# A change to a kernel

A Trainium2 kernel in raw Bass. Each change is traced through the code before it is run; then its result is given, and at the end why.

## The inputs

From the reference program:

~~~python
kernel_name = 'mk_adj_ffn_d1_adj_r2_5cd2df'
~~~

The reference program's inputs, by name, type and shape:

~~~text
x: float32 [8, 1024, 128]
adj: int32 [1024, 1024]
L0_gnn_Wq: float32 [128, 128]
L0_gnn_bq: float32 [128]
L0_gnn_Wk: float32 [128, 128]
L0_gnn_bk: float32 [128]
L0_gnn_Wv: float32 [128, 128]
L0_gnn_bv: float32 [128]
L0_gnn_Wo: float32 [128, 128]
L0_gnn_bo: float32 [128]
L0_gnn_gamma: float32 [128]
L0_gnn_beta: float32 [128]
L0_ffn_Wg: float32 [128, 8]
L0_ffn_bg: float32 [8]
L0_ffn_W1: float32 [8, 128, 256]
L0_ffn_b1: float32 [8, 256]
L0_ffn_W2: float32 [8, 256, 128]
L0_ffn_b2: float32 [8, 128]
~~~

## The kernel

This version passes the check below. Parts that the changes do not touch are left out, as marked.

~~~python
import collections
from contextlib import ExitStack
import numpy as np
import concourse.bass as bass
from concourse import mybir
F32 = mybir.dt.float32
BF16 = mybir.dt.bfloat16
I32 = mybir.dt.int32
U32 = mybir.dt.uint32
ALU = mybir.AluOpType
ACT = mybir.ActivationFunctionType
AXIS = mybir.AxisListType
P = 128
BATCH, SEQ, D = 8, 1024, 128
HEADS, DH = 4, 32
EXPERTS, HIDDEN = 8, 256
BLOCK = 512
TILES = BLOCK // P
TOKENS = BATCH * SEQ
BLOCKS = TOKENS // BLOCK
CHUNKS = SEQ // P
STEPS = BLOCKS * CHUNKS
SQUARES = BLOCK // DH
LN_EPS = 1e-5
SCORE_SCALE = 1.0 / float(np.sqrt(DH))
CLIP = 10.0 * float(np.sqrt(DH))
LAG = 2
E_RING = 3
PARTS = 12
PAIRS = [(a, b) for a in range(EXPERTS) for b in range(a + 1, EXPERTS)]
NP = len(PAIRS)
ROOM = TOKENS // P + 1
SPARE = NP * ROOM
ROW = 260
ID_AT = 2 * D
NOWHERE = 1 << 20
FFN_TILES = (TOKENS + NP * (P - 1)) // P
WAY_IN = HIDDEN + 2
WIDE = WAY_IN + HIDDEN
XT_RING, XN_RING, W_RING, H_RING, O_RING = 9, 3, 3, 3, 6
COPIED_ACT = 12
def sure(v):
    return (v + 1) * TILES - NP * (P - 1) // P
GROUPS = [(12, 0, sure(12)), (14, sure(12), sure(14)), (15, sure(14), FFN_TILES)]
REST = len(GROUPS) - 1
GROUP_OF = {at: g for g, (_, at, _) in enumerate(GROUPS)}
MASKED_AT = GROUPS[REST][1]
LONGEST = max(end - at for _, at, end in GROUPS)
SLOTS = FFN_TILES + 2
SPREAD = [0, 1, 4, 9, 15, 22, 32, 34]
SPAN = SPREAD[-1] + 1
LOWEST = -3.0e38
def code_of(a, b):
    return float(SPREAD[a] + SPREAD[b])
def need(eng, sem, value):
    if value > 0:
        eng.wait_ge(sem, value)
LATE = BLOCKS - 2
def is_block(u):
    return 0 <= u < BLOCKS
def done(u):
    return min(max(u + 1, 0), BLOCKS)
def graph_transformer_layer(nc, x, adjT, wqT, bq, wkT, bk, wvT, bv, woT, bo, gamma, beta,
                            wg, bg, w1, b1T, w2, b2, out):
    ctx = ExitStack()
    with ctx:
        def sb(name, shape, dt=F32):
            return ctx.enter_context(nc.sbuf_tensor(name, shape, dt))
        def sem(name):
            return ctx.enter_context(nc.semaphore(name))
        def sems(name, n):
            return [sem(f"{name}_{k}") for k in range(n)]
        def bank(name, shape):
            return ctx.enter_context(nc.psum_tensor(name, shape, F32))
        x_blocks = x.rearrange("b n d -> (b n) d").rearrange("(v t p) d -> v p t d", t=TILES, p=P)
        out_rows = out.rearrange("b n d -> (b n) d")
        sorted_tiles = nc.dram_tensor("sorted_rows", (SPARE + 1, P, ROW), F32).ap()
        sorted_rows = sorted_tiles.rearrange("a p d -> (a p) d")
        ident = sb("ident", [P, P])
        tri = sb("tri", [P, P], BF16)
        all_ones = sb("all_ones", [P, P], BF16)
# ... lines 82 to 91 left out
        W_Q, W_K, W_V, W_O = range(4)
# ... lines 93 to 105 left out
        b2_rep = sb("b2_rep", [P, EXPERTS, D])
        near = sb("near", [P, 6 * SEQ])
        near_u = near[:].bitcast(U32)
        x_in, xn = (near[:, k * SEQ:(k + 1) * SEQ].rearrange("p (a t d) -> p a t d", a=2, t=TILES) for k in (3, 4))
        xnT = near[:, 5 * SEQ:6 * SEQ].rearrange("p (a n) -> p a n", a=2)
        xnT_bo = sb("xnT_bo", [P, 4, BLOCK])
        q_last, k_last = sb("q_last", [P, BLOCK]), sb("k_last", [P, SEQ])
        v_last = sb("v_last", [P, CHUNKS, D])
        qT = [q_last[:], near[:, 0:BLOCK], near[:, BLOCK:2 * BLOCK]]
        kT = [near[:, SEQ:2 * SEQ], k_last[:]]
        v_sb = [near[:, 2 * SEQ:3 * SEQ].rearrange("p (c d) -> p c d", d=D), v_last[:]]
        e = sb("e", [P, E_RING, HEADS, BLOCK])
        ctx_part = sb("ctx_part", [P, PARTS, SQUARES, DH])
# ... lines 119 to 134 left out
        NG = len(GROUPS)
# ... lines 136 to 161 left out
        owner = sb("owner", [NP, NG, LONGEST])
        table = sb("table", [1, FFN_TILES, 4], I32)
        ln = {}
        both = {name: sb(f"ln13_{name}", [P, 2 * TILES, size])
                for name, size in (("mv", 3), ("minus", 1), ("var", 1), ("rstd", 1), ("shift", 1))}
        for n in ("1", "2", "3"):
            if n == "2":
                of = {name: sb(f"ln2_{name}", [P, TILES, size])
                      for name, size in (("mv", 3), ("minus", 1), ("var", 1), ("rstd", 1), ("shift", 1))}
            else:
                at = int(n) // 3 * TILES
                of = {name: both[name][:, at:at + TILES, :] for name in both}
            ln[n] = dict(stats=sb(f"ln{n}_stats", [P, TILES, 6]), **of,
                         s_stats=sem(f"ln{n}_stats_ready"), s_mv=sem(f"ln{n}_mv_ready"),
                         s_minus=sem(f"ln{n}_minus_ready"), s_var=sem(f"ln{n}_var_ready"),
                         s_rstd=sem(f"ln{n}_rstd_ready"), s_shift=sem(f"ln{n}_shift_ready"),
                         s_out=sem(f"ln{n}_out_ready"), name=n)
        scores_ps = bank("scores_ps", [P, HEADS, BLOCK])
        ctx_ps = bank("ctx_ps", [P, BLOCK])
        z_ps = bank("z_ps", [P, BLOCK])
        job_ps = [bank(f"job_ps{k}", [P, BLOCK]) for k in range(2)]
        def turned_x2_ps(v):
            return job_ps[1] if v < LATE - 2 else job_ps[0]
        def rank_ps(v):
            return job_ps[0] if v in (12, 14) else job_ps[1]
        def turned_ps(v):
            return job_ps[1] if v == 1 else job_ps[0]
        def k_ps(v):
            return job_ps[1] if v <= 1 else job_ps[0]
        def v_ps(v):
            return job_ps[1] if v == 1 else job_ps[0]
        def q_ps(v):
            return (ctx_ps, job_ps[1], job_ps[0])[min(v, 2)]
        table_ps = [job_ps[0]] + [job_ps[1]] * (len(GROUPS) - 1)
        twice_ps = table_ps[REST][:, 2 * P:2 * P + GROUPS[REST][2] - GROUPS[REST][1]]
        experts, part_flat = bound_mem[:, 0, :], bound_mem[:, 1, :]
        B2_SPAN = (EXPERTS - 1) * WIDE + D
        b2_pair = sb("b2_pair", [P, B2_SPAN])
        xt_at = [6 * SEQ + (k - XT_RING) * ROW for k in range(XT_RING)]
        e_flat = e[:].rearrange("p a b c -> p (a b c)")
        xT_at = [k * P for k in range(XN_RING)]
        hid_at = [xT_at[-1] + P + k * 4 * P for k in range(H_RING)]
        o_at = [hid_at[-1] + 4 * P + k * D for k in range(O_RING)]
        wc_at = [k * 2 * WAY_IN for k in range(W_RING)]
        x2b_at = [W_RING * 2 * WAY_IN + k * D for k in range(2)]
        x_loaded = sems("x_loaded", 2)
        post_loaded = sems("post_loaded", 2)
# ... lines 209 to 267 left out
        table_filled, table_ready = sem("table_filled"), sem("table_ready")
        xt_loaded = sems("xt_loaded", XT_RING)
        xt_filled = sem("xt_filled")
        xt_turned = sem("xt_turned")
        w_copied, w_copied_act = sem("w_copied"), sem("w_copied_act")
        hidden_pre = sem("hidden_pre")
        hidden_ready = sem("hidden_ready")
        y_ready = sem("y_ready")
        x2b_ready = sem("x2b_ready")
        o_ready = sem("o_ready")
        out_stored = sems("out_stored", XT_RING)
        both_minus, both_rstd = sem("both_minus_ready"), sem("both_rstd_ready")
        HALF0_D = CHUNKS // 2
        block = ctx.enter_context(nc.Block())
        @block.sync
        def _(sp):
            def row(ap, n, parts=P):
                return ap.rearrange("(a n) -> a n", a=1).to_broadcast([parts, n])
            def column(ap):
                return ap.rearrange("(p a) -> p a", a=1)
            def load_x(v):
                need(sp, ln["1"]["s_out"], v - 1)
                sp.dma_start(x_in[:, v % 2], x_blocks[v]).then_inc(x_loaded[v % 2], 16)
# ... lines 291 to 311 left out
            def load_post(v):
                need(sp, x2_ready, v - 1)
                sp.dma_start(x_post[:, v % 2], x_blocks[v]).then_inc(post_loaded[v % 2], 16)
# ... lines 315 to 332 left out
            sp.wait_ge(q_filled, BLOCKS)
            for i in range(FFN_TILES):
                if i in GROUP_OF:
                    g = GROUP_OF[i]
                    sp.wait_ge(table_ready, g + 1)
                    for k in range(3):
                        sp.wait_ge(scattered[k], 16 * TILES * len(range(k, GROUPS[g][0] + 1, 3)))
                if i == XT_RING:
                    load_post(BLOCKS - 1)
                at = sp.value_load(table[0:1, i, 0:1], min_val=0, max_val=SPARE * P)
                r = i % XT_RING
                need(sp, out_stored[r], 16 * (i // XT_RING))
                sp.dma_start(near[:, xt_at[r]:xt_at[r] + ROW], sorted_rows[bass.ds(at, P), :])\
                    .then_inc(xt_loaded[r], 16)
            for r in range(XT_RING):
                sp.wait_ge(out_stored[r], 16 * len(range(r, FFN_TILES, XT_RING)))
        @block.tensor
        def _(pe):
            def scores(s):
# ... lines 352 to 357 left out
                for h in range(HEADS):
                    rows_of = slice(DH * h, DH * (h + 1))
                    ins = pe.matmul(scores_ps[:, h, :], kT[u // 2 % 2][rows_of, j * P:(j + 1) * P],
                                    qT[u % 3][rows_of, :], start=True, stop=True)
                ins.then_inc(score_ready, 1)
            def context(s):
# ... lines 364 to 368 left out
                for h in range(HEADS):
                    rows_of = slice(DH * h, DH * (h + 1))
                    ins = pe.matmul(ctx_ps[rows_of, :], v_sb[u // 2 % 2][:, j, rows_of], e[:, s % E_RING, h, :],
                                    start=True, stop=True)
                ins.then_inc(ctx_ready, 1)
                if j == 0:
                    need(pe, z_turned, u)
                for h in range(HEADS):
                    rows_of = slice(DH * h, DH * (h + 1))
                    ins = pe.matmul(z_ps[rows_of, :], one_column[:, j, :], e[:, s % E_RING, h, :],
                                    start=j == 0, stop=j == CHUNKS - 1, skip_group_check=True)
                ins.then_inc(z_added, 1)
            def turn_xn(v):
                pe.wait_ge(ln["1"]["s_out"], v + 1)
                need(pe, one_hot_ready, done(v - 5))
                if v == 1:
                    pe.wait_ge(k_ready, 1)
                if v == 2:
                    pe.wait_ge(v_ready, 1)
                for t in range(TILES):
                    ins = pe.transpose(turned_ps(v)[:, t * P:(t + 1) * P], xn[:, v % 2, t, :], ident[:])
                ins.then_inc(xnT_filled, 1)
            def keys(v):
                if v == 0:
                    pe.wait_ge(xnT_ready, 1)
                    pe.wait_ge(bias_ready, 1)
                else:
                    pe.wait_ge(xnT_bo_ready, v + 1)
                pe.matmul(k_ps(v)[:], w_proj[:, W_K, :], xnT[:, v % 2, :], start=True, stop=True)\
                    .then_inc(k_filled, 1)
            def values(v):
                pe.wait_ge(k_ready, v + 1)
                if v == 0:
                    pe.wait_ge(xnT_bo_ready, 1)
                for t in range(TILES):
                    cols = slice(t * P, (t + 1) * P)
                    ins = pe.matmul(v_ps(v)[:, cols], xnT[:, v % 2, cols], w_proj[:, W_V, :], start=True, stop=True)
                ins.then_inc(v_filled, 1)
            def queries(v):
                need(pe, v_ready, v + 1 if v else 0)
                pe.matmul(q_ps(v)[:], w_proj[:, W_Q, :], xnT[:, v % 2, :], start=True, stop=True)\
                    .then_inc(q_filled, 1)
            def turn_xn2(v):
# ... lines 412 to 418 left out
                for t in range(TILES):
                    ins = pe.transpose(turned_x2_ps(v)[:, t * P:(t + 1) * P], x_rows[:, v % 3, t, 0:D], ident[:])
                ins.then_inc(xn2T_filled, 1)
            def gate(v):
                pe.wait_ge(xn2T_ready, v + 1)
                need(pe, q_ready, done(v + 4))
                if v == 0:
                    pe.wait_ge(gates_spread, 1)
                for t in range(TILES):
                    ins = pe.matmul(job_ps[0][:, t * SPAN:(t + 1) * SPAN], xn2T[:, t * P:(t + 1) * P], wg_sb[:],
                                    start=True, stop=True)
                ins.then_inc(gate_filled, 1)
            def rank(v):
                pe.wait_ge(one_hot_ready, v + 1)
                if v == 15:
                    pe.wait_ge(table_ready, 2)
                if rank_ps(v) is job_ps[1]:
                    need(pe, ln["2"]["s_out"], done(v if v == 13 else v + 1))
                to = rank_ps(v)[:, 0:(TILES + 1) * NP].rearrange("p (t n) -> p t n", n=NP)
                pe.matmul(to[:, 0:TILES, :], tri[:], one_hot[:], start=True, stop=False, skip_group_check=True)
                pe.matmul(to[:, TILES, :], all_ones[:], one_hot[:, TILES - 1, :], start=False, stop=False,
                          skip_group_check=True)
                for t in range(TILES - 1):
                    pe.matmul(to[:, t + 1:TILES + 1, :], all_ones[:],
                              one_hot[:, t:t + 1, :].to_broadcast([P, TILES - t, NP]),
                              start=False, stop=False, skip_group_check=True)
                if v == 0:
                    pe.wait_ge(ranks_begun, 1)
                before = first_rank[0:1] if v == 0 else totals[:, (v - 1) % 2]
                pe.matmul(to[:], one_row[:], before.to_broadcast([1, TILES + 1, NP]), start=False, stop=True,
                          skip_group_check=True).then_inc(rank_filled, 1)
            def project(v, tiles=range(TILES)):
                pe.wait_ge(ctxT_ready, v + 1)
                need(pe, ranks_ready, done(v - 1 if v == 14 else v - 2))
                if v <= LATE - 2:
                    need(pe, xn2T_ready, v)
                if v == 15:
                    pe.wait_ge(ln["2"]["s_out"], 15)
                pe.wait_ge(xnT_bo_ready, v + 1)
                for t in tiles:
                    cols = slice(t * P, (t + 1) * P)
                    pe.transpose(job_ps[1][:, cols], xnT_bo[:, v % 4, cols], ident[:])
                    ins = pe.matmul(job_ps[1][:, cols], ctxT[:, cols], w_proj[:, W_O, :], start=False, stop=True,
                                    skip_group_check=True)
                if TILES - 1 in tiles:
                    ins.then_inc(proj_filled, 1)
# ... lines 465 to 476 left out
                ins.then_inc(n_col_filled, 1)
            def ends(g):
                pe.wait_ge(t_col_ready, g + 1)
                pe.matmul(table_ps[g][0:NP, 8:9], tri_pairs[:], t_col[:, g:g + 1], start=True, stop=True)\
                    .then_inc(end_filled, 1)
            def lookup(g):
                n = GROUPS[g][2] - GROUPS[g][1]
                pe.wait_ge(owner_ready, g + 1)
                pe.wait_ge(row_of_ready, g + 1)
                to = table_ps[g][0:1, 16:16 + 4 * n].rearrange("a (k i) -> a k i", k=4)
                if g == REST:
                    pe.wait_ge(twice_own_ready, 1)
                    pe.matmul(twice_ps, all_ones[0:NP, :], twice_own[:, 0:n], start=True, stop=True)
                pe.matmul(to[:, 0, :], one_column[0:NP, 0, 0:1], row_of[:, g, 0:n], start=True, stop=True)
                for k in range(3):
                    ins = pe.matmul(to[:, 1 + k, :], offsets[:, k:k + 1], owner[:, g, 0:n], start=True, stop=True)
                ins.then_inc(table_filled, 1)
            def turn_tile(i):
                r = i % XT_RING
                pe.wait_ge(xt_loaded[r], 16 * (i // XT_RING + 1))
                need(pe, xt_turned, i - 1)
                if i == 0:
                    pe.wait_ge(clipped, STEPS)
                pe.transpose(scores_ps[:, 2 + i % 2, 0:P], near[:, xt_at[r]:xt_at[r] + D], ident[:])\
                    .then_inc(xt_filled, 1)
            def first_product(i):
                pe.wait_ge(xt_turned, i + 1)
                need(pe, hidden_ready, 4 * (i - 1))
                xT = e_flat[:, xT_at[i % XN_RING]:xT_at[i % XN_RING] + P]
                for k in range(4):
                    if k % 2 == 0:
                        if i < COPIED_ACT:
                            pe.wait_ge(w_copied_act, 2 * i + 1 + k // 2)
                        else:
                            pe.wait_ge(w_copied, 2 * (i - COPIED_ACT) + 1 + k // 2)
                    at = wc_at[i % W_RING] + k // 2 * WAY_IN + k % 2 * P
                    ins = pe.matmul(scores_ps[:, i % 2, k * P:(k + 1) * P], part_flat[:, at:at + P], xT,
                                    start=True, stop=True)
                ins.then_inc(hidden_pre, 1)
            ways_out = {}
            def load_ways_out(i):
                if i in GROUP_OF:
                    pe.wait_ge(table_ready, GROUP_OF[i] + 1)
                if i == 0:
                    pe.wait_ge(experts_loaded, 16 * 4)
                _, ways_out[i] = nc.values_load_multi_w_load_instructions(
                    table[0:1, i, 1:3], engines=(mybir.EngineType.PE,), min_val=0, max_val=(EXPERTS - 1) * WIDE,
                    skip_runtime_bounds_check_because="a tile has one pair or none, and these are its constants")
            def second_product(i):
                to = (ctx_ps, z_ps)[i % 2][:, 0:D]
                need(pe, o_ready, i - 1)
                if i == 0:
                    pe.wait_ge(ctx_turned, STEPS)
                if i == 1:
                    pe.wait_ge(z_turned, BLOCKS)
                for k in range(4):
                    pe.wait_ge(hidden_ready, 4 * i + k + 1)
                    h_at = hid_at[i % H_RING] + k * P
                    w_out = experts[:, WAY_IN + k % 2 * D:WAY_IN + k % 2 * D + (EXPERTS - 1) * WIDE + D]
                    ins = pe.matmul(to, e_flat[:, h_at:h_at + P], w_out[:, bass.ds(ways_out[i][k // 2], D)],
                                    start=k == 0, stop=k == 3)
                ins.then_inc(y_ready, 1)
            pe.wait_ge(ident_ready, 1)
            pe.wait_ge(proj_loaded, 16 * 8)
            pe.matmul(job_ps[1][:, 0:1], w_proj[:, W_O, :], bv_sb[:], start=True, stop=True).then_inc(bias_filled, 1)
            turn_xn(0)
            keys(0)
            queries(0)
            for u in range(BLOCKS):
                for j in range(CHUNKS):
                    s = u * CHUNKS + j
# ... lines 548 to 597 left out
            for k in range(SLOTS):
                if k < FFN_TILES:
                    turn_tile(k)
                if k < LAG:
# ... lines 602 to 606 left out
                if k == 12:
                    project(15)
                if k == 13:
                    rank(14)
                if k == 16:
                    columns(1)
                if k == 18:
                    ends(1)
                if k == 20:
                    turn_xn2(15)
                if k == 21:
                    lookup(1)
                if k == 23:
                    rank(15)
                if k == 24:
                    columns(2)
                if k == 26:
                    ends(2)
                if k == 29:
                    lookup(2)
                if k >= 2:
                    load_ways_out(k - 2)
                if 1 <= k <= FFN_TILES:
                    first_product(k - 1)
                if k == 2:
                    rank(13)
                if k == 11:
                    gate(14)
                if k == 21:
                    gate(15)
                if k >= 2:
                    second_product(k - 2)
                if k == 2:
                    project(14)
        @block.scalar
        def _(act):
            def exponentials(s):
                act.wait_ge(clipped, s + 1)
                every = e[:, s % E_RING]
                nc.scalar.activation(every, every, ACT.Exp, scale=SCORE_SCALE).then_inc(exp_done, 1)
            def normalise(l, v, dst, src):
                act.wait_ge(l["s_shift"], v + 1)
                for t in range(TILES):
                    ins = nc.scalar.activation(dst[:, t, :], src[:, t, :], ACT.Identity, bias=l["shift"][:, t, :],
                                               scale=l["rstd"][:, t, :])
                ins.then_inc(l["s_out"], 1)
            def normalise_x(v):
                need(act, xnT_filled, v - 1)
                normalise(ln["1"], v, xn[:, v % 2], x_in[:, v % 2])
            def normalise_proj(v):
                need(act, x2_ready, v)
                normalise(ln["2"], v, n2, job_ps[1][:].rearrange("p (t d) -> p t d", d=D))
            def normalise_x2(v):
                normalise(ln["3"], v, x_rows[:, v % 3, :, 0:D], x_rows[:, v % 3, :, D:2 * D])
            def drain_xnT(v):
                act.wait_ge(xnT_filled, v + 1)
                nc.scalar.activation(xnT[:, v % 2, :], turned_ps(v)[:], ACT.Copy).then_inc(xnT_ready, 1)
                need(act, proj_filled, done(v - 4))
                if v == 0:
                    act.wait_ge(bias_ready, 1)
                nc.scalar.activation(xnT_bo[:, v % 4, :], turned_ps(v)[:], ACT.Identity, bias=bo_all[:, 0:1])\
                    .then_inc(xnT_bo_ready, 1)
            def drain_k(v):
                act.wait_ge(k_filled, v + 1)
                need(act, clipped, CHUNKS * 2 * (v // 2 - 1))
                nc.scalar.activation(kT[v // 2 % 2][:, v % 2 * BLOCK:(v % 2 + 1) * BLOCK], k_ps(v)[:], ACT.Identity,
                                     bias=bk_sb[:, 0:1]).then_inc(k_ready, 1)
            def drain_v(v):
                act.wait_ge(v_filled, v + 1)
                need(act, ctx_ready, CHUNKS * 2 * (v // 2 - 1))
                nc.scalar.activation(v_sb[v // 2 % 2][:, v % 2 * TILES:(v % 2 + 1) * TILES, :],
                                     v_ps(v)[:].rearrange("p (t d) -> p t d", d=D), ACT.Copy).then_inc(v_ready, 1)
            def drain_q(v):
                act.wait_ge(q_filled, v + 1)
                need(act, clipped, CHUNKS * (v - 2))
                nc.scalar.activation(qT[v % 3], q_ps(v)[:], ACT.Identity, bias=bq_sb[:, 0:1])\
                    .then_inc(q_ready, 1)
            def drain_xn2T(v):
                act.wait_ge(xn2T_filled, v + 1)
                need(act, gate_filled, v)
                nc.scalar.activation(xn2T[:], turned_x2_ps(v)[:], ACT.Copy).then_inc(xn2T_ready, 1)
            def drain_turned(i):
                act.wait_ge(xt_filled, i + 1)
                need(act, hidden_pre, i - XN_RING + 1)
                at = xT_at[i % XN_RING]
                nc.scalar.activation(e_flat[:, at:at + P], scores_ps[:, 2 + i % 2, 0:P], ACT.Copy)\
                    .then_inc(xt_turned, 1)
            ways_in = {}
            def load_ways_in(i):
                if i in GROUP_OF:
                    act.wait_ge(table_ready, GROUP_OF[i] + 1)
                _, ways_in[i] = nc.values_load_multi_w_load_instructions(
                    table[0:1, i, 1:3], engines=(mybir.EngineType.Activation,), min_val=0,
                    max_val=(EXPERTS - 1) * WIDE,
                    skip_runtime_bounds_check_because="a tile has one pair or none, and these are its constants")
            def copy_weights(i):
                if i == 0:
                    act.wait_ge(clipped, STEPS)
                    act.wait_ge(experts_loaded, 16 * 4)
                need(act, y_ready, i - W_RING + 1)
                for k in range(2):
                    at = wc_at[i % W_RING] + k * WAY_IN
                    nc.scalar.activation(part_flat[:, at:at + WAY_IN], experts[:, bass.ds(ways_in[i][k], WAY_IN)],
                                         ACT.Copy).then_inc(w_copied_act, 1)
            def gelus(i):
                need(act, y_ready, i - H_RING + 1)
                act.wait_ge(hidden_pre, i + 1)
                for k in range(4):
                    bias_at = wc_at[i % W_RING] + k // 2 * WAY_IN + HIDDEN + k % 2
                    h_at = hid_at[i % H_RING] + k * P
                    nc.scalar.activation(e_flat[:, h_at:h_at + P], scores_ps[:, i % 2, k * P:(k + 1) * P], ACT.Gelu,
                                         bias=part_flat[:, bias_at:bias_at + 1]).then_inc(hidden_ready, 1)
            act.wait_ge(half_ready, 1)
            nc.scalar.activation(minus_one[:], minus_half[:], ACT.Copy, scale=2.0).then_inc(one_ready, 1)
            act.wait_ge(proj_loaded, 16 * 8)
            act.wait_ge(ident_ready, 1)
            normalise_x(0)
            drain_xnT(0)
            drain_k(0)
            drain_q(0)
            normalise_x(1)
            drain_v(0)
            for u in range(BLOCKS):
                for j in range(CHUNKS):
                    s = u * CHUNKS + j
                    exponentials(s)
                    if u == 0:
                        if j == 1:
                            drain_xnT(1)
                            normalise_x(2)
                        if j == 2:
# ... lines 738 to 767 left out
            for k in range(SLOTS):
                if k == 0:
                    act.wait_ge(z_added, STEPS - 1)
                if k == E_RING - 1:
                    act.wait_ge(z_added, STEPS)
                if k < FFN_TILES:
                    drain_turned(k)
                if k < COPIED_ACT:
                    load_ways_in(k)
                    copy_weights(k)
                if k == 5:
                    normalise_proj(14)
                if k == 9:
                    normalise_x2(14)
                if k == 11:
                    drain_xn2T(14)
                if k == 15:
                    normalise_proj(15)
                if k == 19:
                    normalise_x2(15)
                if k == 21:
                    drain_xn2T(15)
                if 1 <= k <= FFN_TILES:
                    gelus(k - 1)
        @block.vector
        def _(dve):
            def begin_statistics(l, v, src):
                need(dve, l["s_out"], v)
                for t in range(TILES):
                    ins = dve.bn_stats(l["stats"][:, t, :], src[:, t, :])
                ins.then_inc(l["s_stats"], 1)
            def end_statistics(l, v):
                dve.wait_ge(l["s_stats"], v + 1)
                for t in range(TILES):
                    ins = dve.bn_aggr(l["mv"][:, t, 0:2], l["stats"][:, t, :])
                ins.then_inc(l["s_mv"], 1)
                dve.wait_ge(l["s_mv"], v + 1)
                if v == 0:
                    dve.wait_ge(ident_ready, 1)
                dve.tensor_reduce(l["var"][:, :, 0], l["mv"][:, :, 1:3], AXIS.X, ALU.add).then_inc(l["s_var"], 1)
            def statistics(l, v, src):
                begin_statistics(l, v, src)
                end_statistics(l, v)
            def prepare_bound(half, c):
                dve.wait_ge(adj_loaded[2 * half + c // 4], 16)
                dve.tensor_scalar(bound[:, half, c, :], bound_i[:, half, c, :], 0.0, 2 * CLIP, ALU.not_equal, ALU.mult)\
                    .then_inc(bound_raw_d, 1)
                dve.wait_ge(bound_raw_d, c + 1)
                dve.tensor_scalar(bound[:, half, c, :], bound[:, half, c, :], CLIP, None, ALU.subtract)\
                    .then_inc(bound_d, 1)
            def clip(s):
# ... lines 819 to 823 left out
                need(dve, z_added, s - E_RING + 1)
                to = bound[:, u % 2, j:j + 1, :].to_broadcast([P, HEADS, BLOCK])
                dve.wait_ge(score_ready, s + 1)
                dve.scalar_tensor_tensor(out=e[:, s % E_RING], in0=scores_ps[:], scalar=-CLIP, in1=to,
                                         op0=ALU.max, op1=ALU.min).then_inc(clipped, 1)
            def turn(s):
                dve.wait_ge(ctx_ready, s + 1)
                u, j = divmod(s - PARTS, CHUNKS)
                if u >= 0:
                    need(dve, ctx_added, (CHUNKS - 1) * u + max(j, 1))
                dve.transpose(ctx_part[:, s % PARTS, :, :].rearrange("p a b -> p (a b)"), ctx_ps[:])\
                    .then_inc(ctx_turned, 1)
            def invert_sums(v):
                dve.wait_ge(z_added, CHUNKS * (v + 1))
                dve.transpose(z_part[:].rearrange("p a b -> p (a b)"), z_ps[:]).then_inc(z_turned, 1)
                dve.wait_ge(z_turned, v + 1)
                need(dve, ctx_scaled, CHUNKS // 2 * (v - 1))
                dve.reciprocal(z_inv[:, v % 2].rearrange("p k s a -> p s (k a)"), z_part[:, :, 0:CHUNKS])\
                    .then_inc(z_inverted, 1)
            def scale_last(j):
                at = (CHUNKS * (BLOCKS - 1) + j) % PARTS
                pair = ctx_part[:, at:at + 2]
                dve.wait_ge(z_inverted, BLOCKS)
                dve.wait_ge(ctx_turned, STEPS)
                dve.tensor_tensor(pair, pair, z_inv[:, (BLOCKS - 1) % 2, j:j + 2].to_broadcast([P, 2, SQUARES, DH]),
                                  ALU.mult).then_inc(last_scaled, 1)
            def add_last(j):
                v = BLOCKS - 1
                to, at = ctx_sum[:, v % 2], (CHUNKS * v + j) % PARTS
                dve.wait_ge(last_scaled, j // 2 + 1)
                if j == 1:
                    need(dve, ctxT_ready, v - 1)
                    first = ctx_part[:, at - 1]
                else:
                    dve.wait_ge(ctx_added, (CHUNKS - 1) * v + j - 1)
                    first = to
                dve.tensor_tensor(to, first, ctx_part[:, at], ALU.add).then_inc(ctx_added, 1)
            def turn_sum(v):
                dve.wait_ge(ctx_added, (CHUNKS - 1) * (v + 1))
                need(dve, proj_filled, v)
                dve.transpose(ctxT[:], ctx_sum[:, v % 2].rearrange("p a b -> p (a b)")).then_inc(ctxT_ready, 1)
# ... lines 865 to 895 left out
            def sum_biases(a):
                if a == 0:
                    dve.wait_ge(rows_loaded, 16 * 5)
                at, n = PAIRS.index((a, a + 1)), EXPERTS - 1 - a
                dve.tensor_tensor(b2_pair[:, at * D:(at + n) * D].rearrange("p (n d) -> p n d", d=D),
                                  b2_rep[:, a + 1:EXPERTS, :], b2_rep[:, a:a + 1, :].to_broadcast([P, n, D]),
                                  ALU.add).then_inc(b2_paired, 1)
            def count_rows(g):
                v = GROUPS[g][0]
                last = totals[:, v % 2, 0, :]
                dve.wait_ge(ranks_ready, v + 1)
                dve.tensor_tensor(n_row[:, g, :], last, first_rank[0:1, 0, :], ALU.subtract).then_inc(n_row_ready, 1)
# ... lines 908 to 938 left out
            def find_rows(g):
                one, n = slice(g, g + 1), GROUPS[g][2] - GROUPS[g][1]
                dve.wait_ge(owner_ready, g + 1)
                if g == REST:
                    dve.tensor_scalar(ahead_col[:], from_col[:, one], back_col[:, one], None, ALU.subtract)\
                        .then_inc(ahead_ready, 1)
                dve.tensor_scalar(row_in[:, g, 0:n], edge[:, 1, 0:n], from_col[:, one], back_col[:, one],
                                  ALU.add, ALU.min).then_inc(row_in_ready, 1)
                if g == REST:
                    dve.wait_ge(ahead_ready, 1)
                    dve.tensor_scalar(twice[:, 0:n], edge[:, 1, 0:n], ahead_col[:], 0.0, ALU.add, ALU.max)\
                        .then_inc(twice_ready, 1)
                dve.wait_ge(row_in_ready, g + 1)
                dve.scalar_tensor_tensor(out=row_of[:, g, 0:n], in0=row_in[:, g, 0:n], scalar=home[:],
                                         in1=owner[:, g, 0:n], op0=ALU.add, op1=ALU.mult).then_inc(row_of_ready, 1)
                if g == REST:
                    dve.wait_ge(twice_ready, 1)
                    dve.tensor_tensor(twice_own[:, 0:n], twice[:, 0:n], owner[:, g, 0:n], ALU.mult)\
                        .then_inc(twice_own_ready, 1)
                if g < REST:
                    dve.tensor_scalar(left_col[:, one], begin_col[:, one], -1.0, float(n), ALU.mult, ALU.add)\
                        .then_inc(left_ready, 1)
                    dve.wait_ge(left_ready, g + 1)
                    dve.scalar_tensor_tensor(out=fit_col[:, one], in0=left_col[:, one], scalar=0.0, in1=t_col[:, one],
                                             op0=ALU.max, op1=ALU.min).then_inc(fit_ready, 1)
                    dve.wait_ge(fit_ready, g + 1)
                    dve.tensor_tensor(done_col[:, g + 1:g + 2], done_col[:, one], fit_col[:, one], ALU.add)\
                        .then_inc(done_ready, 1)
            def write_table(g):
                at, end = GROUPS[g][1:]
                n = end - at
                dve.wait_ge(table_filled, g + 1)
                of = table_ps[g][0:1, 16:16 + 4 * n].rearrange("a (k i) -> a k i", k=4)
                dve.tensor_scalar(table[:, at:end, 0], of[:, 0, :], float(SPARE * P), None, ALU.add)
                if g == REST:
                    dve.tensor_scalar(mask[:, 0:n], twice_ps, row_number[:], float(NOWHERE), ALU.is_gt, ALU.mult)\
                        .then_inc(mask_ready, 1)
                dve.tensor_copy(table[:, at:end, 1:4].rearrange("a i k -> a k i"), of[:, 1:4, :])\
                    .then_inc(table_ready, 1)
            offsets_of = {}
            def load_offsets(i):
                if i in GROUP_OF:
                    dve.wait_ge(table_ready, GROUP_OF[i] + 1)
                first = 1 if i >= COPIED_ACT else 3
                _, loaded = nc.values_load_multi_w_load_instructions(
                    table[0:1, i, first:4], engines=(mybir.EngineType.DVE,), min_val=0, max_val=(EXPERTS - 1) * WIDE,
                    skip_runtime_bounds_check_because="a tile has one pair or none, and these are its constants")
                offsets_of[i] = [None] * (first - 1) + list(loaded)
            def copy_weights(i):
                need(dve, y_ready, i - W_RING + 1)
                for k in range(2):
                    at = wc_at[i % W_RING] + k * WAY_IN
                    dve.tensor_copy(part_flat[:, at:at + WAY_IN], experts[:, bass.ds(offsets_of[i][k], WAY_IN)])\
                        .then_inc(w_copied, 1)
            def add_bias(i):
                x2_at, at = xt_at[i % XT_RING] + D, x2b_at[i % 2]
                dve.wait_ge(xt_filled, i + 1)
                need(dve, o_ready, i - 1)
                if i == 0:
                    dve.wait_ge(b2_paired, EXPERTS - 1)
                dve.tensor_tensor(part_flat[:, at:at + D], near[:, x2_at:x2_at + D],
                                  b2_pair[:, bass.ds(offsets_of[i][2], D)], ALU.add).then_inc(x2b_ready, 1)
            def finish(i):
                dve.wait_ge(y_ready, i + 1)
                dve.wait_ge(x2b_ready, i + 1)
                if i >= O_RING:
                    dve.wait_ge(out_stored[(i - O_RING) % XT_RING], 16 * ((i - O_RING) // XT_RING + 1))
                at = o_at[i % O_RING]
                dve.tensor_tensor(e_flat[:, at:at + D], (ctx_ps, z_ps)[i % 2][:, 0:D],
                                  part_flat[:, x2b_at[i % 2]:x2b_at[i % 2] + D], ALU.add).then_inc(o_ready, 1)
            def statistics_x(v):
                dve.wait_ge(x_loaded[v % 2], 16 * (v // 2 + 1))
                statistics(ln["1"], v, x_in[:, v % 2])
            statistics_x(0)
            dve.wait_ge(bias_filled, 1)
            dve.scalar_tensor_tensor(out=bo_all[:], in0=job_ps[1][:, 0:1], scalar=float(CHUNKS), in1=bo_sb[:],
                                     op0=ALU.mult, op1=ALU.add).then_inc(bias_ready, 1)
            statistics_x(1)
            for c in range(HALF0_D):
                prepare_bound(0, c)
            for u in range(BLOCKS):
                for j in range(CHUNKS):
                    s = u * CHUNKS + j
                    clip(s)
                    if s >= LAG:
                        turn(s - LAG)
                    if s == 0:
                        statistics_x(2)
                    if u == 0 and j >= HALF0_D:
# ... lines 1028 to 1064 left out
            for k in range(SLOTS):
                if COPIED_ACT <= k < FFN_TILES:
                    copy_weights(k)
                if k == 1:
                    turn(STEPS - 2)
                    choose(13)
                if k == 2:
                    turn(STEPS - 1)
                    invert_sums(15)
                if k + 1 < FFN_TILES:
                    load_offsets(k + 1)
                if k == 2:
                    turn_sum(14)
                    place(13)
                if k == 3:
                    dve.wait_ge(proj_filled, 15)
                    statistics(ln["2"], 14, proj_rows)
                if k in (4, 5, 6):
                    scale_last(2 * k - 8)
                if k == 7:
                    dve.wait_ge(x2_ready, 15)
                    statistics(ln["3"], 14, x_rows[:, 14 % 3, :, D:2 * D])
                if k == 8:
                    scale_last(6)
                if k == 13:
                    dve.wait_ge(proj_filled, 16)
                    statistics(ln["2"], 15, proj_rows)
                if k >= 2:
                    add_bias(k - 2)
                if 5 <= k <= 9:
                    add_last(k - 4)
                if k == 9:
                    add_last(6)
                if k == 10:
                    add_last(7)
                    turn_sum(15)
                if k == 11:
                    choose(14)
                if k == 14:
                    place(14)
                    count_rows(1)
                if k == 16:
                    count_tiles(1)
                if k == 16:
                    dve.wait_ge(x2_ready, 16)
                    statistics(ln["3"], 15, x_rows[:, 15 % 3, :, D:2 * D])
                if k == 18:
                    find_owners(1)
                if k == 19:
                    find_rows(1)
                if k == 21:
                    write_table(1)
                    choose(15)
                if k == 23:
                    place(15)
                    count_rows(2)
                if k == 24:
                    count_tiles(2)
                if k == 26:
                    find_owners(2)
                if k == 27:
                    find_rows(2)
                if k == 29:
                    write_table(2)
                if k >= 2:
                    finish(k - 2)
        @block.gpsimd
        def _(pool):
            nc.gpsimd.memset(minus_half[:], -0.5).then_inc(half_ready, 1)
            nc.gpsimd.memset(ident[:], 0.0)
            for n in ("1", "2", "3"):
                nc.gpsimd.memset(ln[n]["mv"][:, :, 2:3], LN_EPS)
            nc.gpsimd.memset(one_row[:], 1.0)
            nc.gpsimd.memset(one_column[:], 0.0)
            nc.gpsimd.memset(tri[:], 1.0)
            nc.gpsimd.memset(tri_pairs[:], 1.0)
            nc.gpsimd.memset(pad_row[:], 0.0)
            nc.gpsimd.memset(wg_sb[:], 0.0)
            nc.gpsimd.memset(bg_row[:], LOWEST)
            nc.gpsimd.memset(x_rows[:, :, :, ID_AT:ROW], 0.0)
            nc.gpsimd.memset(done_col[:, 0:1], 0.0).then_inc(pool_cleared, 1)
            pool.wait_ge(pool_cleared, 1)
            nc.gpsimd.affine_select(out=ident[:], in_=ident[:], compare_op=ALU.not_equal, fill=1.0, base=0,
                                    pattern=[[-1, P]], channel_multiplier=1).then_inc(ident_ready, 1)
            def pool_consts():
                for k in range(CHUNKS):
# ... lines 1151 to 1178 left out
            def prepare_bound(half, c):
                n = c - HALF0_D if half == 0 else HALF0_D + c
                pool.wait_ge(adj_loaded[2 * half + c // 4], 16)
                nc.gpsimd.tensor_scalar(bound[:, half, c, :], bound_i[:, half, c, :], 0.0, -2 * CLIP, ALU.is_equal, ALU.mult)\
                    .then_inc(bound_raw_p, 1)
                pool.wait_ge(bound_raw_p, n + 1)
                nc.gpsimd.tensor_scalar(bound[:, half, c, :], bound[:, half, c, :], CLIP, None, ALU.add)\
                    .then_inc(bound_p, 1)
# ... lines 1187 to 1212 left out
            def scatter(v, tiles=range(TILES)):
                pool.wait_ge(slot_ready, v + 1)
                pool.wait_ge(ln["3"]["s_out"], v + 1)
                pool.wait_ge(id_ready, v + 1)
                for t in tiles:
                    nc.gpsimd.indirect_dma_start(
                        out=sorted_rows, out_offset=bass.IndirectOffsetOnAxis(ap=slot[:, v % 2, t:t + 1], axis=0),
                        in_=x_rows[:, v % 3, t, :], in_offset=None).then_inc(scattered[v % 3], 16)
# ... lines 1221 to 1231 left out
            def add_beta(v):
                pool.wait_ge(post_loaded[v % 2], 16 * (v // 2 + 1))
                nc.gpsimd.tensor_tensor(x_post[:, v % 2], x_post[:, v % 2], beta_row, ALU.add).then_inc(beta_added, 1)
            def scale(v, j):
                if j == 0:
                    pool.wait_ge(z_inverted, v + 1)
                    pool.wait_ge(ctx_turned, CHUNKS * (v + 1))
                at = (CHUNKS * v + j) % PARTS
                pair = ctx_part[:, at:at + 2]
                nc.gpsimd.tensor_tensor(pair, pair, z_inv[:, v % 2, j:j + 2].to_broadcast([P, 2, SQUARES, DH]),
                                        ALU.mult).then_inc(ctx_scaled, 1)
            def add_context(v, j):
                to, at = ctx_sum[:, v % 2], (CHUNKS * v + j) % PARTS
                pool.wait_ge(ctx_scaled, CHUNKS // 2 * v + j // 2 + 1)
                if j == 1:
                    need(pool, ctxT_ready, v - 1)
                    first = ctx_part[:, at - 1]
                else:
                    pool.wait_ge(ctx_added, (CHUNKS - 1) * v + j - 1)
                    first = to
                nc.gpsimd.tensor_tensor(to, first, ctx_part[:, at], ALU.add).then_inc(ctx_added, 1)
            def mask_id(i):
                r, of = i % XT_RING, i - MASKED_AT
                if of == 0:
                    pool.wait_ge(mask_ready, 1)
                pool.wait_ge(xt_loaded[r], 16 * (i // XT_RING + 1))
                id_u = near_u[:, xt_at[r] + ID_AT:xt_at[r] + ID_AT + 1]
                nc.gpsimd.tensor_tensor(id_u, id_u, mask[:, of:of + 1], ALU.add).then_inc(id_masked, 1)
            def store(i):
                pool.wait_ge(o_ready, i + 1)
                need(pool, id_masked, i - MASKED_AT + 1)
                r = i % XT_RING
                at, id_at = o_at[i % O_RING], xt_at[r] + ID_AT
                nc.gpsimd.indirect_dma_start(
                    out=out_rows, out_offset=bass.IndirectOffsetOnAxis(ap=near_u[:, id_at:id_at + 1], axis=0),
                    in_=e_flat[:, at:at + D], in_offset=None, bounds_check=TOKENS - 1, oob_is_err=False)\
                    .then_inc(out_stored[r], 16)
            root(ln["1"], 0)
# ... lines 1270 to 1322 left out
            for k in range(SLOTS):
                if k in (2, 3, 8, 9):
                    scatter(13, (k - 2 if k < 4 else k - 6,))
                if k == 3:
                    root(ln["2"], 14)
                if k == 4:
                    add_residual(14)
                if k == 7:
                    root(ln["3"], 14)
                if k == 9:
                    add_beta(15)
                if k == 13:
                    root(ln["2"], 15)
                if k == 15:
                    add_residual(15)
                if k == 16:
                    root(ln["3"], 15)
                if 17 <= k <= 20:
                    scatter(14, (k - 17,))
                if 24 <= k <= 27:
                    scatter(15, (k - 24,))
                if MASKED_AT <= k - 1 < FFN_TILES:
                    mask_id(k - 1)
                if k >= 2:
                    store(k - 2)
def kernel(x, adj, L0_gnn_Wq, L0_gnn_bq, L0_gnn_Wk, L0_gnn_bk, L0_gnn_Wv, L0_gnn_bv, L0_gnn_Wo, L0_gnn_bo,
           L0_gnn_gamma, L0_gnn_beta, L0_ffn_Wg, L0_ffn_bg, L0_ffn_W1, L0_ffn_b1, L0_ffn_W2, L0_ffn_b2):
    import concourse.bacc as bacc
    from concourse.bass_utils import run_bass_kernel_spmd
    laid = dict(x=x, adjT=np.asarray(adj).T, wqT=np.asarray(L0_gnn_Wq).T, bq=L0_gnn_bq,
                wkT=np.asarray(L0_gnn_Wk).T, bk=L0_gnn_bk, wvT=np.asarray(L0_gnn_Wv).T, bv=L0_gnn_bv,
                woT=np.asarray(L0_gnn_Wo).T, bo=L0_gnn_bo, gamma=L0_gnn_gamma, beta=L0_gnn_beta,
                wg=L0_ffn_Wg, bg=L0_ffn_bg, w1=L0_ffn_W1,
                b1T=np.asarray(L0_ffn_b1).reshape(EXPERTS * 2, P).T, w2=L0_ffn_W2, b2=L0_ffn_b2)
    nc = bacc.Bacc("TRN2", target_bir_lowering=False, num_devices=1)
    arrays, args = {}, []
    for name, value in laid.items():
        a = np.ascontiguousarray(value)
        arrays[f"in_{name}"] = a
        args.append(nc.dram_tensor(f"in_{name}", a.shape, mybir.dt.from_np(a.dtype), kind="ExternalInput").ap())
    out = nc.dram_tensor("out", (BATCH, SEQ, D), F32, kind="ExternalOutput").ap()
    graph_transformer_layer(nc, *args, out)
    results = run_bass_kernel_spmd(nc, [arrays], core_ids=[0])
    return results.results[0]["out"]
~~~

## The check

Each version is built for the chip and then run in the instruction-level simulator with its race detector on. The run must end, and the outputs must be finite and agree with the reference within bounds. A version can fail by a data race, a semaphore race, a deadlock, NaN or inf, wrong values, a read of memory that it has not written, or a refusal by the build. The simulator fills memory that was never written with NaN and refuses most reads of bytes that still belong to an earlier tile.

## Change 1, to the kernel above

~~~diff
--- before.py
+++ after.py
@@ -37,7 +37,8 @@
 FFN_TILES = (TOKENS + NP * (P - 1)) // P
 WAY_IN = HIDDEN + 2
 WIDE = WAY_IN + HIDDEN
-XT_RING, XN_RING, W_RING, H_RING, O_RING = 9, 3, 3, 3, 6
+XT_RING, XN_RING, W_RING, H_RING, O_RING = 9, 4, 5, 4, 6
+FIRST, SECOND = 2, 4
 COPIED_ACT = 12
 def sure(v):
     return (v + 1) * TILES - NP * (P - 1) // P
@@ -46,7 +47,7 @@
 GROUP_OF = {at: g for g, (_, at, _) in enumerate(GROUPS)}
 MASKED_AT = GROUPS[REST][1]
 LONGEST = max(end - at for _, at, end in GROUPS)
-SLOTS = FFN_TILES + 2
+SLOTS = FFN_TILES + SECOND
 SPREAD = [0, 1, 4, 9, 15, 22, 32, 34]
 SPAN = SPREAD[-1] + 1
 LOWEST = -3.0e38
@@ -182,6 +183,12 @@
         job_ps = [bank(f"job_ps{k}", [P, BLOCK]) for k in range(2)]
         def turned_x2_ps(v):
             return job_ps[1] if v < LATE - 2 else job_ps[0]
+        def turned_tile_ps(i):
+            return scores_ps[:, 2 + i % 2, 0:P]
+        def hidden_ps(i, k):
+            return scores_ps[:, i % 2, k * P:(k + 1) * P]
+        def y_ps(i):
+            return (ctx_ps, z_ps)[i % 2][:, 0:D]
         def rank_ps(v):
             return job_ps[0] if v in (12, 14) else job_ps[1]
         def turned_ps(v):
@@ -497,7 +504,7 @@
                 need(pe, xt_turned, i - 1)
                 if i == 0:
                     pe.wait_ge(clipped, STEPS)
-                pe.transpose(scores_ps[:, 2 + i % 2, 0:P], near[:, xt_at[r]:xt_at[r] + D], ident[:])\
+                pe.transpose(turned_tile_ps(i), near[:, xt_at[r]:xt_at[r] + D], ident[:])\
                     .then_inc(xt_filled, 1)
             def first_product(i):
                 pe.wait_ge(xt_turned, i + 1)
@@ -510,7 +517,7 @@
                         else:
                             pe.wait_ge(w_copied, 2 * (i - COPIED_ACT) + 1 + k // 2)
                     at = wc_at[i % W_RING] + k // 2 * WAY_IN + k % 2 * P
-                    ins = pe.matmul(scores_ps[:, i % 2, k * P:(k + 1) * P], part_flat[:, at:at + P], xT,
+                    ins = pe.matmul(hidden_ps(i, k), part_flat[:, at:at + P], xT,
                                     start=True, stop=True)
                 ins.then_inc(hidden_pre, 1)
             ways_out = {}
@@ -523,7 +530,7 @@
                     table[0:1, i, 1:3], engines=(mybir.EngineType.PE,), min_val=0, max_val=(EXPERTS - 1) * WIDE,
                     skip_runtime_bounds_check_because="a tile has one pair or none, and these are its constants")
             def second_product(i):
-                to = (ctx_ps, z_ps)[i % 2][:, 0:D]
+                to = y_ps(i)
                 need(pe, o_ready, i - 1)
                 if i == 0:
                     pe.wait_ge(ctx_turned, STEPS)
@@ -624,18 +631,18 @@
                     ends(2)
                 if k == 29:
                     lookup(2)
-                if k >= 2:
-                    load_ways_out(k - 2)
-                if 1 <= k <= FFN_TILES:
-                    first_product(k - 1)
+                if k >= SECOND:
+                    load_ways_out(k - SECOND)
+                if 0 <= k - FIRST < FFN_TILES:
+                    first_product(k - FIRST)
                 if k == 2:
                     rank(13)
                 if k == 11:
                     gate(14)
                 if k == 21:
                     gate(15)
-                if k >= 2:
-                    second_product(k - 2)
+                if k >= SECOND:
+                    second_product(k - SECOND)
                 if k == 2:
                     project(14)
         @block.scalar
@@ -689,7 +696,7 @@
                 act.wait_ge(xt_filled, i + 1)
                 need(act, hidden_pre, i - XN_RING + 1)
                 at = xT_at[i % XN_RING]
-                nc.scalar.activation(e_flat[:, at:at + P], scores_ps[:, 2 + i % 2, 0:P], ACT.Copy)\
+                nc.scalar.activation(e_flat[:, at:at + P], turned_tile_ps(i), ACT.Copy)\
                     .then_inc(xt_turned, 1)
             ways_in = {}
             def load_ways_in(i):
@@ -714,7 +721,7 @@
                 for k in range(4):
                     bias_at = wc_at[i % W_RING] + k // 2 * WAY_IN + HIDDEN + k % 2
                     h_at = hid_at[i % H_RING] + k * P
-                    nc.scalar.activation(e_flat[:, h_at:h_at + P], scores_ps[:, i % 2, k * P:(k + 1) * P], ACT.Gelu,
+                    nc.scalar.activation(e_flat[:, h_at:h_at + P], hidden_ps(i, k), ACT.Gelu,
                                          bias=part_flat[:, bias_at:bias_at + 1]).then_inc(hidden_ready, 1)
             act.wait_ge(half_ready, 1)
             nc.scalar.activation(minus_one[:], minus_half[:], ACT.Copy, scale=2.0).then_inc(one_ready, 1)
@@ -787,8 +794,8 @@
                     normalise_x2(15)
                 if k == 21:
                     drain_xn2T(15)
-                if 1 <= k <= FFN_TILES:
-                    gelus(k - 1)
+                if 0 <= k - FIRST < FFN_TILES:
+                    gelus(k - FIRST)
         @block.vector
         def _(dve):
             def begin_statistics(l, v, src):
@@ -1004,7 +1011,7 @@
                 if i >= O_RING:
                     dve.wait_ge(out_stored[(i - O_RING) % XT_RING], 16 * ((i - O_RING) // XT_RING + 1))
                 at = o_at[i % O_RING]
-                dve.tensor_tensor(e_flat[:, at:at + D], (ctx_ps, z_ps)[i % 2][:, 0:D],
+                dve.tensor_tensor(e_flat[:, at:at + D], y_ps(i),
                                   part_flat[:, x2b_at[i % 2]:x2b_at[i % 2] + D], ALU.add).then_inc(o_ready, 1)
             def statistics_x(v):
                 dve.wait_ge(x_loaded[v % 2], 16 * (v // 2 + 1))
@@ -1089,8 +1096,8 @@
                 if k == 13:
                     dve.wait_ge(proj_filled, 16)
                     statistics(ln["2"], 15, proj_rows)
-                if k >= 2:
-                    add_bias(k - 2)
+                if k >= SECOND:
+                    add_bias(k - SECOND)
                 if 5 <= k <= 9:
                     add_last(k - 4)
                 if k == 9:
@@ -1126,8 +1133,8 @@
                     find_rows(2)
                 if k == 29:
                     write_table(2)
-                if k >= 2:
-                    finish(k - 2)
+                if k >= SECOND:
+                    finish(k - SECOND)
         @block.gpsimd
         def _(pool):
             nc.gpsimd.memset(minus_half[:], -0.5).then_inc(half_ready, 1)
@@ -1343,8 +1350,8 @@
                     scatter(15, (k - 24,))
                 if MASKED_AT <= k - 1 < FFN_TILES:
                     mask_id(k - 1)
-                if k >= 2:
-                    store(k - 2)
+                if k >= SECOND:
+                    store(k - SECOND)
 def kernel(x, adj, L0_gnn_Wq, L0_gnn_bq, L0_gnn_Wk, L0_gnn_bk, L0_gnn_Wv, L0_gnn_bv, L0_gnn_Wo, L0_gnn_bo,
            L0_gnn_gamma, L0_gnn_beta, L0_ffn_Wg, L0_ffn_bg, L0_ffn_W1, L0_ffn_b1, L0_ffn_W2, L0_ffn_b2):
     import concourse.bacc as bacc
~~~

### Trace

**1. The diff, hunk by hunk.**
- Constants: XN_RING 3 to 4, W_RING 3 to 5, H_RING 3 to 4, with new FIRST = 2 and SECOND = 4. These feed `xT_at`, `hid_at`, `o_at` (in `e_flat`) and `wc_at`, `x2b_at` (in `part_flat`).
- SLOTS = FFN_TILES + 4.
- New helpers `turned_tile_ps`, `hidden_ps`, `y_ps`, used in `turn_tile`, `first_product`, `second_product`, `drain_turned`, `gelus` and `finish`.
- PE loop: `first_product(k - 2)`, `load_ways_out(k - 4)`, `second_product(k - 4)`.
- ACT loop: `gelus(k - 2)`.
- DVE loop: `add_bias(k - 4)`, `finish(k - 4)`.
- Pool loop: `store(k - 4)`; `mask_id(k - 1)` stays.

**2. Numbers.** FFN_TILES = (8192 + 28·127)//128 = 91, so SLOTS = 95. sure(12) = 25 and sure(14) = 33, so the groups are 0–25, 25–33 and 33–91, and MASKED_AT = 33. The last trips: PE `first_product(90)` at k = 92, `second_product(90)` and `store(90)` at k = 94. Guard `0 <= k - FIRST < FFN_TILES` covers 0..90. No tile is lost or invented.

**3. Helpers.** `scores_ps`, `ctx_ps` and `z_ps` are made before them. Each returns the same slice as the text it replaces, so banks and operand legality are unaltered.

**4. `e_flat` layout.** It holds 3·4·512 = 6144 floats. xT takes 0..512, hid takes 512..2560, o takes 2560..3328. All fit. Do the new places overlap attention data still in use? Slot 0 of `e` (0..2048) last holds step 126, slot 1 (2048..4096) step 127. ACT waits `z_added >= 127` at k = 0, so step 126 is consumed before xT is written. hid slot 3, at 2048..2560, enters slot 1; its first writer is `gelus(3)` at k = 5, after the k = 2 `act.wait_ge(z_added, STEPS)`. DVE writes o at 2560 in `finish(0)`, after `y_ready` 1; PE matmuls complete in program order by the Trainium skill's TensorE page, so step 127's reads are over.

**5. `part_flat` layout.** wc takes 5·516 = 2580 floats, x2b ends at 2836. The sister half `experts` is indexed up to 7·514 + 514 = 4112, so both halves of `bound_mem` are at least that wide. The range holds bound chunks 0–5 of half 1, last read by `clip(120..125)`. ACT's first copy waits `clipped >= STEPS`. DVE's first `add_bias` writes chunk 5's bytes after its own clips in its FIFO queue, and its `xt_filled` wait follows PE's `clipped, STEPS` wait. No open read remains.

**6. Ring reuse.**
- xT: `drain_turned(i)` waits `hidden_pre >= i - 3`, so `first_product(i-4)` has read that place.
- Weights: both `copy_weights(i)` wait `y_ready >= i - 4`, so `second_product(i-5)` is done. That product had waited for all four gelus of i-5, which also read the bias columns. At the handoff, DVE's copy 12 goes to ring place 2, last used by tile 7, and waits `y_ready >= 8`, which is tile 7 done.
- hid: `gelus(i)` waits `y_ready >= i - 3`, so tile i-4 was consumed.
- x2b stays two deep and `add_bias(i)` waits `o_ready >= i - 1`, closing tile i-2.
- o: `finish(i)` still waits for the store of i-6.

**7. PSUM.** `turn_tile(i)` waits `xt_turned >= i - 1`; `first_product(i)` waits `hidden_ready >= 4(i-1)`; `second_product(i)` waits `o_ready >= i - 1`. Each leaves at most the other bank with a reader. First uses: PE waits `clipped, STEPS` at tile 0, `ctx_turned, STEPS` at tile 0, `z_turned, BLOCKS` at tile 1. These counts do not depend on the skew.

**8. Does the new skew make a cycle, steady state?** At PE slot k, `first_product(k-2)` needs gelus(k-4) (ACT slot k-2) and weights of k-2 (slot k-2). `second_product(k-4)` needs gelus(k-4), ACT slot k-2, and finish(k-6), DVE slot k-2. ACT slot k: copy needs `second_product(k-5)`, PE slot k-1; gelus(k-2) needs `first_product(k-2)`, PE slot k, and `y_ready >= k-5`, PE slot k-2. DVE slot k: copy needs PE slot k-1; finish needs PE slot k. PE slot k never needs ACT or DVE work that follows its own output, so this is acyclic.

**9. Loads.** Tile i's row load waits for the store of i-9. `turn_tile(k)` needs store(k-9), pool slot k-5, and `mask_id(k-1)` needs store(k-10), slot k-6. Nine places suffice for a five-slot life.

**10. Early side jobs.** At k = 2, PE runs `first_product(0)`, `rank(13)` and `project(14)`; the last no longer follows a second product. Were its hazards closed by that product? It has its own `ctxT_ready >= 15` and `ranks_ready >= 14`; the latter follows `place(13)` reading job_ps[1]. DVE reaches turn_sum(14) and place(13) in slot 2 without needing PE past rank(13). Pool's `add_residual(14)` at slot 4 depends on ACT slot 5, whose `copy_weights(5)` needs `y_ready` 1 from PE slot 4 and whose drain needs tile 5, loaded without any store. Store 0 may follow later; row loads need stores only from tile 9.

**11. Middle side jobs.** PE k = 11: `gate(14)` waits ACT slot 11's `drain_xn2T(14)`, which precedes gelus(9), with `copy_weights(11)` needing second_product(6), PE slot 10. k = 12–13: project(15) and rank(14) need DVE slots 10 and 11; DVE slot 12's copy needs second_product(7), PE slot 11. k = 21: lookup(1) precedes first_product(19), whose weights came in DVE slot 19, and `choose(15)` needs gate(15), after it.

**12. Group edges.** Tile 25 needs `write_table(1)` (DVE slot 21) and scatter(14) (pool slots 17–20, after stores up to 15). Tile 33 needs `write_table(2)` (slot 29) and scatter(15) (slots 24–27, after stores up to 22). `load_offsets(25)` at DVE slot 24 and `load_offsets(33)` at slot 32 come after their tables. `mask_id(33)` at pool slot 34 needs `mask_ready`, DVE slot 29. All earlier.

**13. Registers.** DVE offsets for add_bias now live from slot i-1 to i+4: about three for the newest tile and one for each of five others, against about six before. The Trainium skill gives no register limit. The growth is two.

**14. Left-out lines.** `columns`, `turn_xn2`, `choose`, `place` and others cannot be read; the printed side jobs with their own waits did not lean on the old skew, so nothing there supports a fault.

**15. Forecast.** No fault was found. The riskiest new access is `gelus(3)` writing 2048..2560 in slot 1 of `e`, closed by `act.wait_ge(z_added, STEPS)` at k = 2. The version is expected to pass, with the omitted lines and DVE register pressure as the remaining doubt.

Verdict before the run: it passes the check (chance of passing: 88 in 100).

### Result

The version passed the check.

## Why change 1 passed

A near version failed with a data race:

~~~text
PsumBankConflict: PSUM bank conflict (core 0): Activation READ(scores_ps) and the earlier PE WRITE(scores_ps) both use PSUM bank 3, partitions 0-31, and nothing orders them: the earlier instruction is PE instruction #2002 and engine Activation is only synchronized with PE instructions through #1997.
Prior Instruction I-4191 :  PE Matmult wait:S[xt_loaded_1]>=16 out=[dt.float32@scores_ps_set+1664:[[2048, 128], [1, 128]]] in=[dt.float32@ident_set:[[128, 128], [1, 128]], dt.float32@near_set+4064:[[6144, 128], [1, 128]]] start_tensor_calc=True stop_tensor_calc=True is_transpose=True tile_size=(128, 128) tile_position=(0, 0)  update:S[xt_filled]++1
[cut]
~~~

From that version to this one:

~~~diff
--- before.py
+++ after.py
@@ -40,5 +40,4 @@
 XT_RING, XN_RING, W_RING, H_RING, O_RING = 9, 4, 5, 4, 6
 FIRST, SECOND = 2, 4
-TURNED_RING, HIDDEN_RING, Y_RING = 4, 3, 4
 COPIED_ACT = 12
 def sure(v):
@@ -186,10 +185,9 @@
             return job_ps[1] if v < LATE - 2 else job_ps[0]
         def turned_tile_ps(i):
-            return scores_ps[:, HIDDEN_RING, i % TURNED_RING * P:(i % TURNED_RING + 1) * P]
+            return scores_ps[:, 2 + i % 2, 0:P]
         def hidden_ps(i, k):
-            return scores_ps[:, i % HIDDEN_RING, k * P:(k + 1) * P]
+            return scores_ps[:, i % 2, k * P:(k + 1) * P]
         def y_ps(i):
-            at = i % Y_RING // 2 * D
-            return (ctx_ps, z_ps)[i % 2][:, at:at + D]
+            return (ctx_ps, z_ps)[i % 2][:, 0:D]
         def rank_ps(v):
             return job_ps[0] if v in (12, 14) else job_ps[1]
@@ -504,5 +502,5 @@
                 r = i % XT_RING
                 pe.wait_ge(xt_loaded[r], 16 * (i // XT_RING + 1))
-                need(pe, xt_turned, i - TURNED_RING + 1)
+                need(pe, xt_turned, i - 1)
                 if i == 0:
                     pe.wait_ge(clipped, STEPS)
@@ -511,5 +509,5 @@
             def first_product(i):
                 pe.wait_ge(xt_turned, i + 1)
-                need(pe, hidden_ready, 4 * (i - HIDDEN_RING + 1))
+                need(pe, hidden_ready, 4 * (i - 1))
                 xT = e_flat[:, xT_at[i % XN_RING]:xT_at[i % XN_RING] + P]
                 for k in range(4):
@@ -534,5 +532,5 @@
             def second_product(i):
                 to = y_ps(i)
-                need(pe, o_ready, i - Y_RING + 1)
+                need(pe, o_ready, i - 1)
                 if i == 0:
                     pe.wait_ge(ctx_turned, STEPS)
~~~

The easiest place to break was PSUM bank sharing between PE and the engine draining it. The message names the bank and the partitions, and the Trainium skill's PSUM page gives the rule: two engines may not use one bank and quadrant at once, even at disjoint columns.

Here `turned_tile_ps(i)` returns `scores_ps[:, 2 + i % 2, 0:P]`, so consecutive tiles use banks 2 and 3. `need(pe, xt_turned, i - 1)` makes PE wait until tile i-2, the last user of that bank, has been drained. While ACT drains tile i-1, PE writes the other bank.

The near version put all turned tiles in bank `HIDDEN_RING` = 3, at columns `i % TURNED_RING * P`, and waited only for `i - TURNED_RING + 1`. The prior instruction waits on `xt_loaded_1` and writes offset 1664 = 3·512 + 128, which is tile 1 in bank 3. Its wait count is 1 - 4 + 1 = -2, so `need` emits nothing. The Activation read is likely `drain_turned(0)`, since tile 0's `xt_filled` does not cover tile 1's transpose. The columns differ, but the bank is the same.

The deeper SBUF rings are covered by waits computed from their sizes, such as `need(act, hidden_pre, i - XN_RING + 1)`.

The trace in hindsight. The forecast was right. Step 7 decided it: the waits leave "at most the other bank with a reader", which is the property the near version lacked. Recounted: 91 tiles, 95 slots, group edges 25 and 33, `e_flat` up to 3328, `part_flat` up to 2836, and about eight live DVE offsets against six.

Steps 10 and 11 leaned on left-out lines: what `place`, `choose` and `add_residual` wait on and increment. Step 5 inferred the bound layout from an unprinted allocation. Step 14 extended this to all unseen side jobs. The pass settles these doubts, and the register pressure of step 13, for the build and simulator only; a chip run is not run.

To carry over. When a pipeline is deepened by enlarging rings, check PSUM reuse by bank and quadrant rather than by column: slots packed into one bank need the writer to wait for the other engine's reads of that bank, or those reads to wait for the writes, even when their columns differ.
